# A change to a kernel

A Trainium2 kernel in raw Bass. Each change is traced through the code before it is run; then its result is given, and at the end why.

## The inputs

From the reference program:

~~~python
kernel_name = 'mk_cond_seq_d2_seqx_r4_4bc551'
~~~

The reference program's inputs, by name, type and shape:

~~~text
x: float32 [2, 1024, 288]
cond_1152: float32 [2, 288]
L0_cond_W_qkv: float32 [288, 864]
L0_cond_b_qkv: float32 [864]
L0_cond_W_proj: float32 [288, 288]
L0_cond_b_proj: float32 [288]
L0_cond_W_fc1: float32 [288, 1152]
L0_cond_b_fc1: float32 [1152]
L0_cond_W_fc2: float32 [1152, 288]
L0_cond_b_fc2: float32 [288]
L0_cond_W_ada: float32 [288, 1728]
L0_cond_b_ada: float32 [1728]
L1_cond_qkv_w: float32 [288, 864]
L1_cond_qkv_b: float32 [864]
L1_cond_proj_w: float32 [288, 288]
L1_cond_proj_b: float32 [288]
L1_cond_fc1_w: float32 [288, 1152]
L1_cond_fc1_b: float32 [1152]
L1_cond_fc2_w: float32 [1152, 288]
L1_cond_fc2_b: float32 [288]
L1_cond_ada_w: float32 [288, 1728]
L1_cond_ada_b: float32 [1728]
~~~

## The kernel

This version passes the check below. Parts that the changes do not touch are left out, as marked.

~~~python
from contextlib import ExitStack
import concourse.bass as bass
from concourse import mybir
F32 = mybir.dt.float32
F16 = mybir.dt.float16
BF16 = mybir.dt.bfloat16
ALU = mybir.AluOpType
ACT = mybir.ActivationFunctionType
AX = mybir.AxisListType
P = 128
B, L, C = 2, 1024, 288
H, D = 16, 18
FF = 4 * C
NT = B * L // P
TB = L // P
KB = 2
R = C - KB * P
EPS = 1e-6
HS, WS = 16.0, 64.0
UN = 1.0 / (HS * WS)
HG = 4
NG = B * H // HG
PARTS = 6
MR = 96
MROWS = 3 * HG
SK = PARTS * D + MROWS
# ... lines 27 to 29 left out
VW = 32
NW_QKV, NW_FC1, NW_FC2 = 3 * C, FF, C
def hidden_blocks_kernel(nc, x, cond, qkv_w, qkv_b, proj_w, proj_b, fc1_w, fc1_b, fc2_w, fc2_b,
                         ada_w, ada_b, identity, ones_rows, lo_rows, max_rows, zeros, out):
    gelus = [ACT.Gelu_apprx_tanh, ACT.Gelu]
    with ExitStack() as ctx:
        def sb(name, shape, dt=F32):
            return ctx.enter_context(nc.sbuf_tensor(name, shape, dt))
        def sem(name):
            return ctx.enter_context(nc.semaphore(name))
# ... lines 40 to 42 left out
        stacks = sb("stacks", [P, 2, 2, HG, L], BF16)
        stage = sb("stage", [P, 2, TB, HG, SK], BF16)
# ... lines 45 to 47 left out
        w_qkv = sb("w_qkv", [P, 5, NW_QKV], F16)
# ... lines 49 to 51 left out
        w_raw = sb("w_raw", [P, FF])
        w_mask = sb("w_mask", [P, FF], F16)
        ada = sb("ada", [P, B, 6, C])
# ... lines 55 to 76 left out
        cond_t = sb("cond_t", [96, 3 * B])
        silu_t = sb("silu_t", [96, 3 * B])
# ... lines 79 to 88 left out
        free2 = stacks[:].rearrange("p a m h n -> p (a m h n)")
# ... lines 90 to 92 left out
        ada_next = v_sb[:].rearrange("p t h d -> p (t h d)")[:, 0:B * 6 * C].rearrange(
            "p (b s n) -> p b s n", b=B, s=6)
        free3 = qk_sb[:].rearrange("p t n -> p (t n)")
        ada_w_sb = free3[0:96, 0:3 * 6 * C].rearrange("p (k n) -> p k n", k=3)
        ada_b_sb = free3[:, 3 * 6 * C:4 * 6 * C]
        cond_bc = free3[0:96, 4 * 6 * C:4 * 6 * C + 6 * P].rearrange("p (k n) -> p k n", n=P)
        bn_first = free3[:, 4 * 6 * C + 6 * P:4 * 6 * C + 6 * P + 6 * NT].rearrange("p (t n) -> p t n", n=6)
        ps = ctx.enter_context(nc.psum_tensor("ps", [P, 8, 512], F32))
        def bank(i):
            return ps[:, i, :]
# ... lines 103 to 108 stand in the diff
        free4 = stage[:].rearrange("p m t h s -> p (m t h s)").bitcast(F32)
        free5 = v_group[:].rearrange("p u k h d -> p (u k h d)")
        qk_prod = free2[:, 0:2 * D * H * H].bitcast(F32)
        qk_pair = free2[:, 2 * D * H * H:3 * D * H * H].bitcast(F32)
        ev_low = free4[:, 0:H // 2 * C]
        ev_high = [free4[:, H // 2 * C:H // 2 * C + H // 4 * C],
                   free5[:, 0:H // 4 * C]]
        head_s = free5[:, H // 4 * C:H // 4 * C + H * H].rearrange("p (h k) -> p h k", h=H)
        head_e = [o_cols[:, i, 0:H * H].rearrange("p (h k) -> p h k", h=H) for i in range(2)]
        head_max = o_cols[:, 0, H * H:H * H + H]
        head_sum = [o_cols[:, 0, H * H + H * (i + 1):H * H + H * (i + 2)] for i in range(2)]
        head_rec = [o_cols[:, 1, H * H + H * i:H * H + H * (i + 1)] for i in range(2)]
        turned_out = nc.dram_tensor("turned_out", (B, H, L, D), F32, kind="Internal").ap()
        qk_mult, qk_paired, qk_summed = sem("qk_mult"), sem("qk_paired"), sem("qk_summed")
        head_top, head_sub, head_exp = sem("head_top"), sem("head_sub"), sem("head_exp")
        head_total, head_inv = sem("head_total"), sem("head_inv")
# ... lines 125 to 132 stand in the diff
                                                      sem("rstd_ready"))
        xn_done = [sem(f"xn_done{i}") for i in range(3)]
        h_ready = [sem(f"h_ready{i}") for i in range(3)]
        hi_ready = [sem(f"hi_ready{i}") for i in range(3)]
        lo_ready = [sem(f"lo_ready{i}") for i in range(3)]
        turned = [sem(f"turned{i}") for i in range(3)]
# ... lines 139 to 145 stand in the diff
        scores_ready, probs_ready, pv_done = sem("scores_ready"), sem("probs_ready"), sem("pv_done")
        o_copied, o_turned, recip_done, o_ready = (sem("o_copied"), sem("o_turned"), sem("recip_done"),
                                                   sem("o_ready"))
        proj_mm, proj_y, x_mid = sem("proj_mm"), sem("proj_y"), sem("x_mid")
        fc1_mm, g_ready, g_hi, g_split = sem("fc1_mm"), sem("g_ready"), sem("g_hi"), sem("g_split")
        fc2_mm, fc2_y, fc2_g, x_new = sem("fc2_mm"), sem("fc2_y"), sem("fc2_g"), sem("x_new")
        out_done = sem("out_done")
        N_CONST = 8
        CONSTS = 16 * 4
        FULL, MIXED = 1, 6
        def weight_jobs(l):
            jobs = []
            for w, b, dst, n, done in ((qkv_w[l], qkv_b[l], w_qkv, NW_QKV, (qkv_mm, NT * l)),
                                       (proj_w[l], proj_b[l], w_proj, C, (proj_mm, NT * l)),
                                       (fc1_w[l], fc1_b[l], w_fc1, NW_FC1, (fc1_mm, 4 * FT * l))):
                for k in range(KB):
                    jobs.append(([(slice(0, P), w[k * P:(k + 1) * P, :])], n, dst[:, k, :], dst[:, KB + k, :], done))
                src = [(slice(R * i, R * i + R), w[KB * P:C, :]) for i in range(3)]
                src += [(slice(3 * R + i, 3 * R + i + 1), b.rearrange("(a n) -> a n", a=1)) for i in range(2)]
                src += [(slice(3 * R + 2, P), zeros[0:R - 2, 0:n])]
                jobs.append((src, n, dst[:, 4, :], None, done))
            fc2_v = fc2_w[l].rearrange("(f p) n -> p f n", p=P)
            for f0, f1 in ((0, 4), (4, 8), (8, 9)):
                n = (f1 - f0) * C
                jobs.append(([(slice(0, P), fc2_v[:, f0:f1, :])], n,
                             w_fc2[:, 0, f0:f1, :].rearrange("p f n -> p (f n)"),
                             w_fc2[:, 1, f0:f1, :].rearrange("p f n -> p (f n)"), (fc2_mm, NT * l)))
            return jobs
        JOBS = [weight_jobs(l) for l in range(2)]
        NJ = len(JOBS[0])
        QKV_JOBS, PROJ_JOBS, FC1_JOBS = 3, 6, 9
        ACT_JOBS = [(0, i) for i in range(QKV_JOBS)] + [(1, i) for i in range(QKV_JOBS, NJ)]
        LAG = 6
        FIRST, LAST = 8, NT
        PEELED = [n for n in range(NT + LAG + 1) if n < FIRST or n >= LAST]
        JOB_AT = {PEELED[i + 1]: QKV_JOBS + i for i in range(NJ - QKV_JOBS)}
# ... lines 182 to 190 stand in the diff
        FIRST_SIDE, END_SIDE, M_SLOT = 1, SLOTS - 2, SLOTS - 2
        side = []
        for j in range(HG):
            for i in range(2 * TB):
                if i in (4, 8) and j + 1 < HG:
                    side.append(("T", i // 4 - 1, j + 1))
                side.append(("S", j, i // 2, i % 2))
        cut = [len(side) * n // (END_SIDE - FIRST_SIDE) for n in range(END_SIDE - FIRST_SIDE + 1)]
        def slot_side(n):
            if n == 0:
                return [("T", 0, 0), ("T", 1, 0)], [], []
            if n == M_SLOT:
                return [], [], [("M",)]
            if n > M_SLOT:
                return [], [], []
            steps = side[cut[n - FIRST_SIDE]:cut[n - FIRST_SIDE + 1]]
# ... lines 207 to 212 stand in the diff
        NT_STEPS = 2 * HG
        NS_STEPS = 2 * TB * HG
        O_SLOTS = (SLOTS // QC + 1, 1)
        block = ctx.enter_context(nc.Block())
        @block.sync
        def _(sp):
            def load_ada(l):
                if l:
                    sp.wait_ge(part_step, 2 * PSTEPS * NG * l)
# ... lines 222 to 249 stand in the diff
            load_weights(0, 1, NJ)
            load_ada(1)
            load_weights(1, 0, QKV_JOBS)
            load_weights(1, QKV_JOBS, QKV_JOBS + 1)
            sp.wait_ge(fc2_y, NT)
            sp.dma_start(fc2_bias[:], fc2_b[1].rearrange("(a n) -> a n", a=1).to_broadcast([P, C])
                         ).then_inc(fc2_bias_in, 16)
            load_weights(1, QKV_JOBS + 1, NJ)
            for b in range(B):
                for t in range(TB):
                    sp.wait_ge(head_o, TB * b + t + 1)
                    sp.dma_start(turned_out[b, :, t * P:(t + 1) * P, :].rearrange("h p d -> p h d"),
                                 v_sb[:, TB * b + t, :, 0:D]).then_inc(o_stored, 16)
                sp.wait_ge(o_stored, 16 * TB * (b + 1))
                rows = turned_out[b].rearrange("h (a r) d -> (h a) (r d)", r=H).rearrange(
                    "(t p) (h d) -> p t h d", p=P, h=H)
                for t in range(TB):
                    sp.dma_start(v_sb[:, TB * b + t, :, 0:D], rows[:, t]).then_inc(o_loaded, 16)
            o_v = out.rearrange("b (t p) n -> p (b t) n", p=P)
            for c in range(4):
                sp.wait_ge(x_new, NT + 4 * c + 4)
                sp.dma_start(o_v[:, 4 * c:4 * c + 4, :], x_sb[:, 4 * c:4 * c + 4, :]).then_inc(out_done, 16)
            sp.wait_ge(out_done, 64)
        @block.gpsimd
        def _(pool):
            steps = [0]
            def chain(ins):
                steps[0] += 1
                ins.then_inc(w_step, 1)
                pool.wait_ge(w_step, steps[0])
# ... lines 280 to 286 stand in the diff
                    chain(nc.gpsimd.tensor_copy(dst_hi, w_raw[:, 0:n]))
                    if dst_lo is None:
                        chain(nc.gpsimd.tensor_scalar(w_mask[:, 0:n], dst_hi, lo_row[:, 0:1], None, ALU.mult))
                        last = nc.gpsimd.tensor_tensor(dst_hi, w_raw[:, 0:n], w_mask[:, 0:n], ALU.subtract)
                    else:
                        last = nc.gpsimd.tensor_tensor(dst_lo, w_raw[:, 0:n], dst_hi, ALU.subtract)
                    last.then_inc(w_ready, 1)
            def finish_weights(l, i):
# ... lines 295 to 303 stand in the diff
                    t = s - 6
                    pool.wait_ge(ev_mult, t + 1)
                    for i in range(2):
                        low = ev_low[:, H // 4 * C * i:H // 4 * C * (i + 1)]
                        nc.gpsimd.tensor_tensor(low, low, ev_high[i], ALU.add).then_inc(ev_paired, 1)
                if not isinstance(s, int) or s < NT:
                    pool.wait_ge(hi_ready[0], NT + s + 1)
                    nc.gpsimd.tensor_tensor(hs[u][:, 1, :], hn[u], hs[u][:, 0, :], ALU.subtract
                                            ).then_inc(lo_ready[0], 1)
                if not isinstance(s, int) or 0 <= s - 3 < NT:
# ... lines 314 to 318 left out
                    nc.gpsimd.tensor_tensor(qk_pair, qk_prod[:, 0:half], qk_prod[:, half:2 * half], ALU.add
# ... lines 320 to 324 left out
            def cut_parts(src, m, order, n):
                st = stage[:, m].rearrange("p t h s -> p (t h) s")
                src4 = src.rearrange("p t (h d) -> p t h d", d=D)
# ... lines 328 to 331 left out
                first = [order.index(i) for i in (1, 2, 3)]
# ... lines 333 to 336 left out
                nc.gpsimd.tensor_tensor(rs4, src4, z4, ALU.add).then_inc(part_step, 1)
                pool.wait_ge(part_step, PSTEPS * n + 1)
                nc.gpsimd.tensor_tensor(at(first[0]), rs, z3, ALU.add).then_inc(part_step, 1)
                pool.wait_ge(part_step, PSTEPS * n + 2)
                nc.gpsimd.tensor_tensor(rs, rs, at(first[0]), ALU.subtract).then_inc(part_step, 1)
                pool.wait_ge(part_step, PSTEPS * n + 3)
                nc.gpsimd.tensor_tensor(at(first[1]), rs, z3, ALU.add).then_inc(part_step, 1)
                pool.wait_ge(part_step, PSTEPS * n + 4)
                last = nc.gpsimd.tensor_tensor(at(first[2]), rs, at(first[1]), ALU.subtract)
                for part in range(PARTS):
# ... lines 347 to 350 left out
                    for lo, hi in pieces:
                        zeros_in = zero_col[:].unsqueeze(1).to_broadcast([P, TB * HG, hi - lo])
                        last = nc.gpsimd.tensor_tensor(at(part, lo, hi), at(f, lo, hi), zeros_in, ALU.add)
                last.then_inc(part_step, 1)
            def add_projection(l, t):
                pool.wait_ge(proj_y, NT * l + t + 1)
                nc.gpsimd.tensor_tensor(x_sb[:, t, :], x_sb[:, t, :], y_sb[:, t % 2, :], ALU.add
# ... lines 358 to 360 left out
            def group_parts(l, p, u, first_round):
# ... lines 362 to 366 left out
                else:
                    pool.wait_ge(stack_turned, NT_STEPS * n)
                for m, order in ((0, (1, 1, 2, 1, 3, 2)), (1, (1, 2, 1, 3, 1, 2))):
                    cols = bass.ds(p * (HG * D) + (1 - m) * C, HG * D)
                    cut_parts(qk_sb[:, TB * u:TB * (u + 1), cols], m, order, 2 * n + m)
                if first_round:
                    pool.wait_ge(v_ready, NT * l + TB * (u + 1))
                else:
                    pool.wait_ge(pv_done, SLOTS * (n - 1))
                nc.gpsimd.tensor_tensor(v_group[:, u, :, :, 0:D + 1],
                                        v_sb[:, TB * u:TB * (u + 1), bass.ds(p * HG, HG), :],
                                        zero_col[:].unsqueeze(1).unsqueeze(1).to_broadcast([P, TB, HG, D + 1]),
                                        ALU.add).then_inc(vg_ready, 1)
            chain(nc.gpsimd.memset(power[:], -0.5))
            chain(nc.gpsimd.memset(zero_col[:], 0.0))
# ... lines 382 to 385 left out
            for i in range(QKV_JOBS):
                finish_weights(0, i)
            for l in range(2):
                if l == 0:
# ... lines 390 to 394 left out
                    split_weights(0, QKV_JOBS, NJ)
# ... lines 396 to 421 left out
                if l == 0:
                    split_weights(1, 0, QKV_JOBS)
                def add_mlp(t):
# ... lines 425 to 429 left out
                    nc.gpsimd.tensor_tensor(x_sb[:, t, :], x_sb[:, t, :], y_sb[:, t % 2, :],
                                            ALU.add).then_inc(x_new, 1)
# ... lines 432 to 439 left out
        def _(dve):
# ... lines 441 to 453 left out
            def statistics(t, n):
# ... lines 455 to 459 left out
                nc.vector.tensor_tensor(mean_var[:, t, :], mv[:, 0, :], eps_pair[:], ALU.add
                                        ).then_inc(stat_ready, 1)
            def normalise(ph, t, u, n, k, b, s):
                nc.vector.scalar_tensor_tensor(xn[u], x_sb[:, t, :], mean_var[:, t, 0:1], ada[:, b, s + 1, :],
                                               ALU.subtract, ALU.mult).then_inc(xn_done[ph], 1)
                dve.wait_ge(rstd_ready, k + 1)
                dve.wait_ge(xn_done[ph], n + 1)
                nc.vector.scalar_tensor_tensor(hn[u], xn[u], rstd[:, bass.ds(t, 1)], ada[:, b, s, :],
                                               ALU.mult, ALU.add).then_inc(h_ready[ph], 1)
            def low_part(ph, i, n):
                dve.wait_ge(hi_ready[ph], n + 1)
                nc.vector.tensor_tensor(hs4[i][:, 1, :], hn[i % 2], hs4[i][:, 0, :], ALU.subtract
                                        ).then_inc(lo_ready[ph], 1)
            def add_ada_bias(l):
                dst = ada_next if l else ada
                dve.wait_ge(ada_in, 32 * (l + 1))
                for i in range(4 * B):
                    b, q = divmod(i, 4)
# ... lines 478 to 484 stand in the diff
                if l:
                    dve.wait_ge(x_new, NT)
                dve.wait_ge(ada_sum, 4 * B * (l + 1))
                nc.vector.tensor_scalar(ada[:, :, 0:4:3, :], src[:, :, 0:4:3, :], HS, None, ALU.mult)
                last = nc.vector.tensor_scalar(ada[:, :, 1:5:3, :], src[:, :, 1:5:3, :], 1.0, HS,
                                               ALU.add, ALU.mult)
                if l:
                    last = nc.vector.tensor_copy(ada[:, :, 2:6:3, :], src[:, :, 2:6:3, :])
                last.then_inc(ada_ready, 1)
# ... lines 494 to 497 left out
            def reduce_scores(g, k, bk):
                j, i = divmod(k, 2 * TB)
                dve.wait_ge(max_mm, NS_STEPS * g + k + 1)
                nc.vector.reduce_max(row_max[:, j, i // 2, i % 2:i % 2 + 1], bank(bk), AX.X
                                     ).then_inc(max_done, 1)
            def split_maxima(g):
# ... lines 504 to 512 left out
                nc.vector.tensor_tensor(rest, neg, at[:, :, :, 0], ALU.subtract).then_inc(split_done, 1)
# ... lines 514 to 516 left out
                nc.vector.tensor_tensor(at[:, :, :, 2], rest, at[:, :, :, 1], ALU.subtract
                                        ).then_inc(parts_ready, 1)
            def place_maxima(g, par, bk):
                dve.wait_ge(max_turned, g + 1)
                for j in range(HG):
                    nc.vector.tensor_copy(stacks[MR:MR + MROWS, par, 1, j, :],
                                          bank16(bk, BF16)[MR:MR + MROWS, :]).then_inc(max_row, 1)
            def normalise_o(g, p, u, c, bk):
                o = bank(bk).rearrange("p (k d) -> p k d", d=VW)
                dve.wait_ge(o_turned, QC * g + c + 1)
                nc.vector.reciprocal(o_recip[:, c].unsqueeze(2), o[:, :, D:D + 1]).then_inc(recip_done, 1)
                dve.wait_ge(recip_done, QC * g + c + 1)
                t0, n = TB * u + TB // QC * c, TB // QC
                nc.vector.tensor_tensor(
                    v_sb[:, t0:t0 + n, bass.ds(p * HG, HG), 0:D],
                    o[:, :, 0:D].rearrange("p (t h) d -> p t h d", h=HG),
                    o_recip[:, c].rearrange("p (t h) -> p t h", h=HG).unsqueeze(3).to_broadcast([P, n, HG, D]),
# ... lines 534 to 544 stand in the diff
                        if done == NS_STEPS:
                            split_maxima(g)
                    elif step[0] == "M":
                        place_maxima(g, par, side_bank(bk))
                    bk += 1
                return bk, done
            def attention_half(l, p, u, bk, with_side, first):
                g, done = NG * l + 2 * p + u, 0
                for n in range(SLOTS):
                    if n == O_SLOTS[0]:
                        normalise_o(g, p, u, 0, side_bank(bk))
                        bk += 1
                    if n == O_SLOTS[1] and not first:
                        normalise_o(g - 1, p if u else p - 1, 1 - u, 1, side_bank(bk))
# ... lines 559 to 562 left out
            def attention():
                bk, done = 0, 0
                for n in range(SLOTS):
# ... lines 566 to 573 left out
                normalise_o(NG - 1, HG - 1, 1, 1, side_bank(bk))
            def take_projection(l, t, u, peeled):
# ... lines 576 to 579 left out
                nc.vector.scalar_tensor_tensor(y_sb[:, u, :], bank(2 + u)[:, 0:C], UN, ada[:, t // TB, 2, :],
                                               ALU.mult, ALU.mult).then_inc(proj_y, 1)
            def proj_low(l, t, u):
                dve.wait_ge(hi_ready[1], NT * l + t + 1)
                nc.vector.scalar_tensor_tensor(hs[u][:, 1, :].rearrange("p (h d) -> p h d", d=D),
                                               v_sb[:, t, :, 0:D], HS,
                                               hs[u][:, 0, :].rearrange("p (h d) -> p h d", d=D),
                                               ALU.mult, ALU.subtract).then_inc(lo_ready[1], 1)
            def proj_step(l, s, u):
# ... lines 589 to 602 left out
                if inside(5):
                    nc.vector.bn_aggr(mv[:, 0, :], bn[:, 0, :]).then_inc(stat_agg, 1)
                    dve.wait_ge(stat_agg, n + 1)
                    nc.vector.tensor_tensor(mean_var[:, s - 5, :], mv[:, 0, :], eps_pair[:], ALU.add
# ... lines 607 to 609 left out
            def mlp_chunk(l, c, last):
                for f in range(FT):
                    n = FT * (4 * l + c) + f
                    if not last and f % 2 == 0:
# ... lines 614 to 619 left out
                    nc.vector.scalar_tensor_tensor(gs[:, f, 1, :], g_sb[f % 2], HS, gs[:, f, 0, :],
                                                   ALU.mult, ALU.subtract).then_inc(g_split, 1)
                for i in range(4 + 2):
                    if i < 4:
# ... lines 624 to 627 left out
                        nc.vector.scalar_tensor_tensor(y_sb[:, i % 2, :], bank(4 + i % 2)[:, 0:C], UN,
                                                       fc2_bias[:], ALU.mult, ALU.add).then_inc(fc2_y, 1)
# ... lines 630 to 642 left out
            def subtract_maxima(t):
                sums = bank(6)[:, 0:H * H].rearrange("p (h k) -> p h k", h=H)
# ... lines 645 to 649 left out
                nc.vector.tensor_tensor(head_s, sums, head_max.unsqueeze(2).to_broadcast([P, H, H]),
                                        ALU.subtract).then_inc(head_sub, 1)
            def weigh_v(t, u):
# ... lines 653 to 655 left out
                nc.vector.tensor_reduce(head_sum[u], head_e[u], AX.X, ALU.add).then_inc(head_total, 1)
                def part(dst, k0, k1):
                    n = k1 - k0
                    return nc.vector.tensor_tensor(
                        dst.rearrange("p (k h d) -> p k h d", k=n, h=H),
# ... lines 661 to 671 left out
            def normalise_heads(t, u):
                dve.wait_ge(head_inv, t + 1)
                dve.wait_ge(ev_summed, t + 1)
                nc.vector.tensor_tensor(v_sb[:, t, :, 0:D], bank(7)[:, 0:C].rearrange("p (h d) -> p h d", d=D),
# ... lines 676 to 684 left out
                    multiply_qk(s - 3)
                if inside(4):
                    subtract_maxima(s - 4)
                if inside(5):
                    weigh_v(s - 5, 1 - u)
                if inside(6):
                    normalise_heads(s - 6, u)
            def spread_cond():
                nc.vector.tensor_copy(cond_bc, silu_t[:].unsqueeze(2).to_broadcast([96, 3 * B, P])
# ... lines 694 to 700 stand in the diff
            for t in range(NT):
                nc.vector.bn_aggr(mean_var[:, t, :], bn_first[:, t, :]).then_inc(stat_agg, 1)
            dve.wait_ge(stat_agg, NT)
            nc.vector.tensor_scalar(mean_var[:, :, 1:2], mean_var[:, :, 1:2], EPS, None, ALU.add
                                    ).then_inc(stat_ready, NT)
            add_ada_bias(0)
            for l in range(2):
                scale_ada(l)
                if l == 0:
# ... lines 710 to 741 left out
                        i = (0, 1, None, 2, 3)[t - NT]
                        mlp_normalise(l, i, i)
                dve.wait_ge(fc2_bias_in, 16 * (l + 1))
                low_part(2, 3, NT * l + 3)
                mlp_chunk(l, 0, False)
                if l == 0:
                    add_ada_bias(1)
                with dve.Fori(1, 3) as c:
                    mlp_chunk(l, c, False)
# ... lines 751 to 757 stand in the diff
                src, n, dst_hi, dst_lo, (done, count) = JOBS[l][i]
                def chain(ins):
# ... lines 760 to 770 stand in the diff
                def inside(lag):
                    return not isinstance(s, int) or 0 <= s - lag < NT
                if inside(0):
                    high_part(0, u, NT + s, 2)
                if inside(2):
                    take_qkv(1, s - 2, u)
                if inside(0):
                    take_hT(0, u, NT + s, hT[u])
                if inside(4):
# ... lines 780 to 786 left out
            for i in range(QKV_JOBS):
                scale_weights(0, i)
            def high_part(ph, i, n, gap):
# ... lines 790 to 792 left out
                nc.scalar.activation(hs4[i][:, 0, :], hn[i % 2], ACT.Copy).then_inc(hi_ready[ph], 1)
            def take_hT(ph, u, n, dst):
                act.wait_ge(turned[ph], n + 1)
                nc.scalar.activation(dst, bank16(u, F16)[:, 0:5 * P].rearrange("p (k n) -> p k n", k=5),
                                     ACT.Copy).then_inc(hT_ready[ph], 1)
            def take_qkv(l, t, u):
                act.wait_ge(qkv_mm, NT * l + t + 1)
                nc.scalar.activation(qk_sb[:, t, 0:C], bank(2 + 2 * u)[:, 0:C], ACT.Copy, scale=UN * D ** -0.5)
                k = ps[:, 2 + 2 * u:4 + 2 * u, :].rearrange("p b n -> p (b n)")[:, C:C + 2 * (512 - C)]
                nc.scalar.activation(qk_sb[:, t, C:2 * C].rearrange("p (x n) -> p x n", x=2),
                                     k.rearrange("p (x n) -> p x n", x=2)[:, :, 0:C // 2], ACT.Copy, scale=UN
                                     ).then_inc(qk_ready, 1)
                nc.scalar.activation(v_sb[:, t, :, 0:D], bank(3 + 2 * u)[:, C // 2:HALF].rearrange(
                    "p (h d) -> p h d", d=D), ACT.Copy, scale=UN).then_inc(v_ready, 1)
            def qkv_tile(l, t, u, peeled):
                high_part(0, u, NT * l + t, 0 if peeled and l == 0 else 2)
                if not peeled:
                    take_qkv(l, t - 2, u)
                take_hT(0, u, NT * l + t, hT[u])
# ... lines 812 to 822 stand in the diff
                return bk, k
            def exponents(g, n, first, u_first, after_first):
                s = SLOTS * g + n
                if not first:
                    act.wait_ge(pv_done, s - 1)
                for pair in range(2):
                    if pair and n == KT:
                        copy_o(g, 0, u_first)
                    if pair and n == 0 and not u_first:
# ... lines 832 to 837 left out
            def copy_o(g, c, first):
                act.wait_ge(pv_done, SLOTS * g + KT * (c + 1))
                if not first:
                    act.wait_ge(o_turned, QC * (g - 1) + c + 1)
                nc.scalar.activation(o_cols[:, c, :], bank(6), ACT.Copy).then_inc(o_copied, 1)
            def attention_half(l, p, u, bk, with_side, first):
                g, k = NG * l + 2 * p + u, 0
                for n in range(SLOTS):
# ... lines 846 to 851 left out
            def attention():
                bk, k = 0, 0
                for n in range(SLOTS):
# ... lines 855 to 863 left out
            def proj_step(l, s, u):
                if not isinstance(s, int) or s < NT:
                    if not isinstance(s, int) or l or s > 1:
                        act.wait_ge(turned[1], NT * l + s - 1)
                    nc.scalar.activation(hs[u][:, 0, :].rearrange("p (h d) -> p h d", d=D), v_sb[:, s, :, 0:D],
                                         ACT.Copy, scale=HS).then_inc(hi_ready[1], 1)
                if not isinstance(s, int) or s:
                    take_hT(1, 1 - u, NT * l + s - 1, hT[1 - u])
            def mlp_chunk(l, c, last):
                t1 = 4 * (c + 1)
                for f in range(FT):
# ... lines 875 to 878 left out
                    nc.scalar.activation(g_sb[f % 2], bank(2 + f % 2), gelus[l], scale=UN).then_inc(g_ready, 1)
# ... lines 880 to 882 left out
                    nc.scalar.activation(gs[:, f, 0, :], g_sb[f % 2], ACT.Copy, scale=HS).then_inc(g_hi, 1)
                    if not last and f % 2 == 1:
                        high_part(2, f // 2, NT * l + t1 + f // 2, 4)
                if not last:
# ... lines 887 to 932 left out
        def _(pe):
            def turn(ph, u, n, first, parts=None, banks=2):
# ... lines 935 to 937 left out
                at = bank16(u, F16)
# ... lines 939 to 943 left out
                for i, part in enumerate((both[:, 0, KB * P:C], both[:, 1, KB * P:C], both[:, 0, KB * P:C],
                                          ones_blk[:])):
                    mm = nc.tensor.transpose(at[R * i:R * (i + 1), 4 * P:5 * P], part, ident16[:])
                mm.then_inc(turned[ph], 1)
            PRODUCTS = [(0, 0), (2, 0), (0, 2), (1, 1), (3, 1), (1, 3), (4, 4)]
            def qkv_mms(l, t, u, first):
# ... lines 950 to 953 left out
                for i, (a, w) in enumerate(PRODUCTS):
                    for o in range(2):
                        mm = nc.tensor.matmul(bank(2 + 2 * u + o)[:, 0:HALF], hT[u][:, a, :],
                                              w_qkv[:, w, o * HALF:(o + 1) * HALF],
                                              start=(i == 0), stop=(i == len(PRODUCTS) - 1))
                mm.then_inc(qkv_mm, 1)
            def head_step(s, u):
# ... lines 961 to 964 left out
                if inside(6):
# ... lines 966 to 968 left out
                    for k in range(H // 2):
                        if k % (H // 4) == 0:
                            pe.wait_ge(ev_paired, 2 * t + 1 + k // (H // 4))
                        mm = nc.tensor.matmul(bank(7)[:, 0:C], ident[:], ev_low[:, k * C:(k + 1) * C],
                                              start=(k == 0), stop=(k == H // 2 - 1))
                    mm.then_inc(ev_summed, 1)
                if inside(0):
                    turn(0, u, NT + s, isinstance(s, int) and s < 2)
                if inside(3):
                    t = s - 3
                    if not isinstance(s, int) or t:
                        pe.wait_ge(head_sub, t)
                    pe.wait_ge(qk_paired, t + 1)
                    for d in range(D // 2):
# ... lines 983 to 988 stand in the diff
                if step[0] == "T":
                    _, m, j = step
                    k = count["T"]
                    if k == 0:
                        pe.wait_ge(part_step, 2 * PSTEPS * (g + 1))
                    for t in range(TB):
                        mm = nc.tensor.transpose(bank16(bk, BF16)[0:SK, t * P:(t + 1) * P],
# ... lines 996 to 1012 stand in the diff
                    count["S"] += 1
                    return max_done, NS_STEPS * g + k + 1
                pe.wait_ge(parts_ready, g + 1)
                for t in range(TB):
                    mm = nc.tensor.transpose(bank16(bk, BF16)[MR:MR + MROWS, t * P:(t + 1) * P],
                                             max_parts[:, t, :], identb[:])
                mm.then_inc(max_turned, 1)
                return max_row, HG * (g + 1)
            def scores(g, u, n, pair, first):
                c, kt = divmod(n, KT)
                s = SLOTS * g + n
# ... lines 1024 to 1027 left out
                for j in (2 * pair, 2 * pair + 1):
                    mm = nc.tensor.matmul(bank(2 + j), stacks[0:SK, u, 0, j, kt * P:(kt + 1) * P],
                                          stacks[0:SK, u, 1, j, c * 512:(c + 1) * 512], start=True, stop=True)
                mm.then_inc(scores_ready, 1)
            def weigh(g, u, n, first):
                c, kt = divmod(n, KT)
                pe.wait_ge(probs_ready, 2 * (SLOTS * g + n) + 2)
# ... lines 1035 to 1038 left out
                for j in range(HG):
                    mm = nc.tensor.matmul(bank(6)[VW * j:VW * (j + 1), :], v_group[:, u, kt, j, :],
                                          probs[:, n % 2, j, :], start=(kt == 0), stop=(kt == KT - 1))
                mm.then_inc(pv_done, 1)
            def turn_o(g, c, bk, freed):
# ... lines 1044 to 1046 left out
                for q in range(TB // QC):
                    mm = nc.tensor.transpose(bank(bk)[:, q * P:(q + 1) * P], o_cols[:, c, q * P:(q + 1) * P],
                                             ident[:])
                mm.then_inc(o_turned, 1)
                return o_ready, QC * g + c + 1
            def attention_half(l, p, u, bk, recent, with_side, last, first):
                g, count = NG * l + 2 * p + u, {"T": 0, "S": 0}
                def side(steps, bk):
                    for step in steps:
                        freed = side_step(g + 1, 1 - u, step, count, side_bank(bk), recent.pop(0))
# ... lines 1057 to 1059 left out
                for n in range(SLOTS):
                    before, between, after = slot_side(n) if with_side else ([], [], [])
                    if n == O_SLOTS[0]:
                        recent.append(turn_o(g, 0, side_bank(bk), recent.pop(0)))
                        bk += 1
                    if n == O_SLOTS[1] and not first:
                        recent.append(turn_o(g - 1, 1, side_bank(bk), recent.pop(0)))
                        bk += 1
                    bk = side(before, bk)
                    if n < SLOTS - 1:
# ... lines 1070 to 1074 left out
                    else:
                        if not last:
                            scores(g + 1, 1 - u, 0, 0, False)
                        weigh(g, u, n, first)
                        if not last:
                            scores(g + 1, 1 - u, 0, 1, False)
                return bk
            def attention():
                bk, count = 0, {"T": 0, "S": 0}
                recent = [(hT_ready[0], NT - 1), (hT_ready[0], NT), (ada_sum, 4 * B)]
                for n in range(SLOTS):
                    for step in steps_of(n):
                        recent.append(side_step(0, 0, step, count, side_bank(bk), recent.pop(0)))
# ... lines 1088 to 1103 left out
                turn_o(NG - 1, 1, side_bank(bk), recent.pop(0))
            def proj_mms(l, t, u, first):
# ... lines 1106 to 1109 left out
                for i, (a, w) in enumerate(PRODUCTS):
                    mm = nc.tensor.matmul(bank(2 + u)[:, 0:C], hT[u][:, a, :], w_proj[:, w, :],
                                          start=(i == 0), stop=(i == len(PRODUCTS) - 1))
                mm.then_inc(proj_mm, 1)
            def proj_step(l, s, u):
                if not isinstance(s, int) or s > 1:
                    proj_mms(l, s - 2, u, isinstance(s, int) and s < 4)
                turn(1, u, NT * l + s, isinstance(s, int) and s < 2)
            def mlp_chunk(l, c, last):
                pe.wait_ge(hT_ready[2], NT * l + 4 * (c + 1))
                for f in range(FT):
# ... lines 1121 to 1123 left out
                    for i, (a, w) in enumerate(PRODUCTS):
                        mm = nc.tensor.matmul(bank(2 + f % 2), w_fc1[:, w, f * P:(f + 1) * P], h2T[:, a, :],
                                              start=(i == 0), stop=(i == len(PRODUCTS) - 1))
                    mm.then_inc(fc1_mm, 1)
                if not last:
                    for i in range(4):
                        turn(2, MLP_BANKS[i], NT * l + 4 * (c + 1) + i, False, hs4[i], 4)
                pe.wait_ge(g_split, FT * (4 * l + c + 1))
                for i in range(4):
# ... lines 1133 to 1135 left out
                    for f in range(FT):
                        for a, w in ((0, 0), (1, 0), (0, 1)):
                            mm = nc.tensor.matmul(bank(4 + i % 2)[:, 0:C], gs[:, f, a, i * P:(i + 1) * P],
                                                  w_fc2[:, w, f, :], start=(f == 0 and (a, w) == (0, 0)),
                                                  stop=(f == FT - 1 and (a, w) == (0, 1)))
                    mm.then_inc(fc2_mm, 1)
            def conditioning(l):
                pe.wait_ge(cond_ready, l + 1)
                pe.wait_ge(ada_in, 32 * (l + 1))
                if l:
# ... lines 1146 to 1155 stand in the diff
            pe.wait_ge(const_ready, 1)
            conditioning(0)
            for l in range(2):
# ... lines 1159 to 1164 stand in the diff
                    qkv_mms(l, 0, 0, True)
                    turn(0, 0, 2, False)
                    qkv_mms(l, 1, 1, True)
                    turn(0, 1, 3, False)
                    with pe.Fori(2, TB) as i:
                        for u in range(2):
                            qkv_mms(l, 2 * i + u - 2, u, False)
                            turn(0, u, 2 * i + u, False)
                    for u in range(2):
                        qkv_mms(l, NT - 2 + u, u, False)
                    attention()
                else:
                    pe.wait_ge(w_ready, NJ + QKV_JOBS)
# ... lines 1178 to 1182 left out
                    for s in range(LAST, NT + LAG + 1):
                        head_step(s, s % 2)
                        for n in early_proj(s):
                            if n == 0:
                                pe.wait_ge(w_ready, NJ + PROJ_JOBS)
# ... lines 1188 to 1198 left out
                for i in range(4):
                    turn(2, MLP_BANKS[i], NT * l + i, l == 0, hs4[i], 4)
                pe.wait_ge(w_ready, NJ * (l + 1))
                mlp_chunk(l, 0, False)
                if l == 0:
                    conditioning(1)
                    pe.wait_ge(ada_sum, 4 * B * 2)
# ... lines 1206 to 1213 left out
def kernel(**inputs):
# ... lines 1215 to 1238 left out
    out = nc.dram_tensor("out_0", (B, L, C), F32, kind="ExternalOutput").ap()
# ... lines 1240 to 1242 left out
~~~

## The check

Each version is built for the chip and then run in the instruction-level simulator with its race detector on. The run must end, and the outputs must be finite and agree with the reference within bounds. A version can fail by a data race, a semaphore race, a deadlock, NaN or inf, wrong values, a read of memory that it has not written, or a refusal by the build. The simulator fills memory that was never written with NaN and refuses most reads of bytes that still belong to an earlier tile. The race detector takes semaphore waits and drains, with what follows from them, as order. Queue order serves between TensorE's matmuls and transposes, except in the row-tile case below; on another engine it does not order a compute instruction's write after an earlier compute instruction's read, whatever the distance. It also counts as data races, when nothing orders them, two engines on one PSUM bank and 32-partition quadrant, reads included; two matmuls from different row tiles of one tiling mode into one bank and quadrant; and two Pool instructions in which different Q7 cores both read or both write the same 16 partitions, the cores being counted from each operand's start partition. A wait on an engine's compute instruction covers its earlier compute instructions. Most reads of SBUF or PSUM bytes last written under another tensor's name are refused, padding included.

## Change 1, to the kernel above

~~~diff
--- before.py
+++ after.py
@@ -103,6 +103,8 @@
         HALF = 3 * C // 2
         def bank16(i, dt):
             return ps[:, i, :].bitcast(dt)
+        def ada_bank(l, i):
+            return 6 + i % 2 if l else i
         MLP_BANKS = (0, 1, 6, 7)
         def side_bank(i):
             return (0, 1, 7)[i % 3]
@@ -125,8 +127,9 @@
         ev_mult, ev_paired, ev_summed, head_o = sem("ev_mult"), sem("ev_paired"), sem("ev_summed"), sem("head_o")
         o_stored, o_loaded = sem("o_stored"), sem("o_loaded")
         const_in, const_ready = sem("const_in"), sem("const_ready")
-        x_in, ada_in, fc2_bias_in = sem("x_in"), sem("ada_in"), sem("fc2_bias_in")
+        x_in, cond_in, ada_in, fc2_bias_in = sem("x_in"), sem("cond_in"), sem("ada_in"), sem("fc2_bias_in")
         w_in, w_ready, w_step, w_scaled = sem("w_in"), sem("w_ready"), sem("w_step"), sem("w_scaled")
+        w_first = [sem(f"w_first{i}") for i in range(3)]
         silu_ready, cond_ready = sem("silu_ready"), sem("cond_ready")
         ada_mm, ada_sum, ada_ready = sem("ada_mm"), sem("ada_sum"), sem("ada_ready")
         stat_raw, stat_agg, stat_ready, rstd_ready = (sem("stat_raw"), sem("stat_agg"), sem("stat_ready"),
@@ -139,7 +142,7 @@
         hT_ready = [sem(f"hT_ready{i}") for i in range(3)]
         qkv_mm, qk_ready, v_ready = sem("qkv_mm"), sem("qk_ready"), sem("v_ready")
         part_step, vg_ready = sem("part_step"), sem("vg_ready")
-        stack_turned, stack_ready, stack_first = sem("stack_turned"), sem("stack_ready"), sem("stack_first")
+        stack_turned, stack_by_act, stack_by_dve = sem("stack_turned"), sem("stack_by_act"), sem("stack_by_dve")
         max_mm, max_done, neg_done, split_done = (sem("max_mm"), sem("max_done"), sem("neg_done"),
                                                   sem("split_done"))
         parts_ready, max_turned, max_row = sem("parts_ready"), sem("max_turned"), sem("max_row")
@@ -182,9 +185,15 @@
         def early_proj(s):
             first = NT + 2
             return (2 * (s - first), 2 * (s - first) + 1) if first <= s < first + TB // 2 else ()
+        def raw(l, i):
+            if (l, i) in ACT_JOBS[1:QKV_JOBS]:
+                return stacks[:].rearrange("p a m h n -> p (a m h n)").bitcast(F32)[:, NW_QKV * (i - 1):NW_QKV * i]
+            return w_raw[:, 0:JOBS[l][i][1]]
         def loaded(l, i):
-            jobs = (JOBS[0] + JOBS[1])[0:NJ * l + i + 1]
-            return 16 * sum(len(job[0]) for job in jobs)
+            if (l, i) in ACT_JOBS[0:QKV_JOBS]:
+                return w_first[i], 16 * len(JOBS[l][i][0])
+            jobs = (JOBS[0] + JOBS[1])[QKV_JOBS:NJ * l + i + 1]
+            return w_in, 16 * sum(len(job[0]) for job in jobs)
         def scaled(l, i):
             return sum(2 + (JOBS[a][b][3] is None) for a, b in ACT_JOBS[0:ACT_JOBS.index((l, i)) + 1])
         SLOTS = 2 * KT
@@ -207,6 +216,8 @@
             between, after = (len(steps) + 1) // 4, len(steps) // 2
             before = len(steps) - between - after
             return steps[:before], steps[before:before + between], steps[before + between:]
+        BY_DVE = [(0, 0), (1, 0)]
+        TURNS = [step[1:] for n in range(SLOTS) for step in sum(slot_side(n), []) if step[0] == "T"]
         def steps_of(n):
             return sum(slot_side(n), [])
         PSTEPS = 5
@@ -222,28 +233,27 @@
                 sp.dma_start(ada_w_sb, ada_w[l].rearrange("(k p) n -> p k n", p=96)).then_inc(ada_in, 16)
                 sp.dma_start(ada_b_sb, ada_b[l].rearrange("(a n) -> a n", a=1).to_broadcast([P, 6 * C])
                              ).then_inc(ada_in, 16)
+            with nc.allow_non_contiguous_dma(reason="576 numbers"):
+                for b in range(B):
+                    sp.dma_start(cond_t[:].rearrange("p (k b) -> p k b", b=B)[:, :, b],
+                                 cond[b].rearrange("(k p) -> p k", p=96)).then_inc(cond_in, 16)
             sp.dma_start(ident[:], identity).then_inc(const_in, 16)
             sp.dma_start(ones_raw[:], ones_rows).then_inc(const_in, 16)
             sp.dma_start(max_raw[:], max_rows).then_inc(const_in, 16)
             sp.dma_start(lo_row[:], lo_rows).then_inc(const_in, 16)
-            with nc.allow_non_contiguous_dma(reason="576 numbers"):
-                for b in range(B):
-                    sp.dma_start(cond_t[:].rearrange("p (k b) -> p k b", b=B)[:, :, b],
-                                 cond[b].rearrange("(k p) -> p k", p=96)).then_inc(x_in, 16)
             load_ada(0)
             x_v = x.rearrange("b (t p) n -> p (b t) n", p=P)
             for q in range(4):
                 sp.dma_start(x_sb[:, 4 * q:4 * q + 4, :], x_v[:, 4 * q:4 * q + 4, :]).then_inc(x_in, 16)
             def load_weights(l, lo, hi):
                 for i in range(lo, hi):
-                    if NJ * l + i:
+                    if NJ * l + i >= QKV_JOBS:
                         sp.wait_ge(w_ready, NJ * l + i)
                     for rows, src in JOBS[l][i][0]:
-                        n = JOBS[l][i][1]
-                        dst = w_raw[rows, 0:n]
+                        dst = raw(l, i)[rows, :]
                         if len(src.shape) == 3:
                             dst = dst.rearrange("p (f n) -> p f n", n=C)
-                        sp.dma_start(dst, src).then_inc(w_in, 16)
+                        sp.dma_start(dst, src).then_inc(loaded(l, i)[0], 16)
             load_weights(0, 0, 1)
             sp.dma_start(fc2_bias[:], fc2_b[0].rearrange("(a n) -> a n", a=1).to_broadcast([P, C])
                          ).then_inc(fc2_bias_in, 16)
@@ -280,7 +290,7 @@
             def split_weights(l, first, end):
                 for i in range(first, end):
                     src, n, dst_hi, dst_lo, (done, count) = JOBS[l][i]
-                    pool.wait_ge(w_in, loaded(l, i))
+                    pool.wait_ge(*loaded(l, i))
                     if l:
                         pool.wait_ge(done, count)
                     chain(nc.gpsimd.tensor_scalar(w_raw[:, 0:n], w_raw[:, 0:n], WS, None, ALU.mult))
@@ -295,9 +305,9 @@
                 _, n, dst_hi, dst_lo, _ = JOBS[l][i]
                 pool.wait_ge(w_scaled, scaled(l, i))
                 if dst_lo is None:
-                    last = nc.gpsimd.tensor_tensor(dst_hi, w_raw[:, 0:n], w_mask[:, 0:n], ALU.subtract)
+                    last = nc.gpsimd.tensor_tensor(dst_hi, raw(l, i), w_mask[:, 0:n], ALU.subtract)
                 else:
-                    last = nc.gpsimd.tensor_tensor(dst_lo, w_raw[:, 0:n], dst_hi, ALU.subtract)
+                    last = nc.gpsimd.tensor_tensor(dst_lo, raw(l, i), dst_hi, ALU.subtract)
                 last.then_inc(w_ready, 1)
             def head_step(s, u):
                 if not isinstance(s, int) or 0 <= s - 6 < NT:
@@ -478,7 +488,7 @@
                     cols = slice(q * 6 * C // 4, (q + 1) * 6 * C // 4)
                     dve.wait_ge(ada_mm, 4 * B * l + i + 1)
                     nc.vector.tensor_tensor(dst[:, b].rearrange("p s n -> p (s n)")[:, cols],
-                                            bank(6 + i % 2)[:, 0:6 * C // 4], ada_b_sb[:, cols], ALU.add
+                                            bank(ada_bank(l, i))[:, 0:6 * C // 4], ada_b_sb[:, cols], ALU.add
                                             ).then_inc(ada_sum, 1)
             def scale_ada(l):
                 src = ada_next if l else ada
@@ -534,11 +544,11 @@
                     ALU.mult).then_inc(o_ready, 1)
             def side_slot(g, par, n, bk, done):
                 for step in steps_of(n):
-                    if step[0] == "T" and step[2] == 0:
-                        k = NT_STEPS * g + step[1] + 1
-                        dve.wait_ge(stack_turned, k)
-                        nc.vector.tensor_copy(stacks[0:SK, par, step[1], 0, :], bank16(side_bank(bk), BF16)[0:SK, :]
-                                              ).then_inc(stack_first, 1)
+                    if step[0] == "T" and step[1:] in BY_DVE:
+                        _, m, j = step
+                        dve.wait_ge(stack_turned, NT_STEPS * g + TURNS.index((m, j)) + 1)
+                        nc.vector.tensor_copy(stacks[0:SK, par, m, j, :], bank16(side_bank(bk), BF16)[0:SK, :]
+                                              ).then_inc(stack_by_dve, 1)
                     elif step[0] == "S":
                         reduce_scores(g, done, side_bank(bk))
                         done += 1
@@ -694,7 +704,7 @@
                                       ).then_inc(cond_ready, 1)
             dve.wait_ge(silu_ready, 1)
             spread_cond()
-            dve.wait_ge(x_in, 16 * 6)
+            dve.wait_ge(x_in, 16 * 4)
             for t in range(NT):
                 nc.vector.bn_stats(bn_first[:, t, :], x_sb[:, t, :]).then_inc(stat_raw, 1)
             dve.wait_ge(stat_raw, NT)
@@ -751,7 +761,7 @@
                 mlp_chunk(l, 3, True)
         @block.scalar
         def _(act):
-            act.wait_ge(x_in, 16 * 6)
+            act.wait_ge(cond_in, 16 * B)
             nc.scalar.activation(silu_t[:], cond_t[:], ACT.Silu).then_inc(silu_ready, 1)
             steps = [0]
             def scale_weights(l, i):
@@ -760,11 +770,11 @@
                     steps[0] += 1
                     ins.then_inc(w_scaled, 1)
                     act.wait_ge(w_scaled, steps[0])
-                act.wait_ge(w_in, loaded(l, i))
+                act.wait_ge(*loaded(l, i))
                 if l:
                     act.wait_ge(done, count)
-                chain(nc.scalar.activation(w_raw[:, 0:n], w_raw[:, 0:n], ACT.Copy, scale=WS))
-                chain(nc.scalar.activation(dst_hi, w_raw[:, 0:n], ACT.Copy))
+                chain(nc.scalar.activation(raw(l, i), raw(l, i), ACT.Copy, scale=WS))
+                chain(nc.scalar.activation(dst_hi, raw(l, i), ACT.Copy))
                 if dst_lo is None:
                     chain(nc.scalar.activation(w_mask[:, 0:n], dst_hi, ACT.Copy, scale=lo_row[:, 0:1]))
             def head_step(s, u):
@@ -812,11 +822,11 @@
             def take_stack(g, par, step, k, bk):
                 act.wait_ge(stack_turned, NT_STEPS * g + k + 1)
                 nc.scalar.activation(stacks[0:SK, par, step[1], step[2], :], bank16(bk, BF16)[0:SK, :],
-                                     ACT.Copy).then_inc(stack_ready, 1)
+                                     ACT.Copy).then_inc(stack_by_act, 1)
             def side_slot(g, par, n, bk, k):
                 for step in steps_of(n):
                     if step[0] == "T":
-                        if step[2]:
+                        if step[1:] not in BY_DVE:
                             take_stack(g, par, step, k, side_bank(bk))
                         k += 1
                     bk += 1
@@ -983,6 +993,9 @@
                         mm = nc.tensor.matmul(bank(6)[:, 0:H * H], ident[:], qk_pair[:, d * H * H:(d + 1) * H * H],
                                               start=(d == 0), stop=(d == D // 2 - 1))
                     mm.then_inc(qk_summed, 1)
+            def stack_taken(g, m, j):
+                mine = [turn for turn in TURNS if (turn in BY_DVE) == ((m, j) in BY_DVE)]
+                return (stack_by_dve if (m, j) in BY_DVE else stack_by_act), len(mine) * g + mine.index((m, j)) + 1
             def side_step(g, par, step, count, bk, freed):
                 sem_freed, value = freed
                 pe.wait_ge(sem_freed, value)
@@ -996,17 +1009,13 @@
                                                  stage[:, m, t, j, :], identb[:])
                     mm.then_inc(stack_turned, 1)
                     count["T"] += 1
-                    if j == 0:
-                        return stack_first, 2 * g + m + 1
-                    return stack_ready, (NT_STEPS - 2) * g + k - 1
+                    return stack_taken(g, m, j)
                 if step[0] == "S":
                     _, j, t, half = step
                     k = count["S"]
                     if k % (2 * TB) == 0:
-                        if j == 0:
-                            pe.wait_ge(stack_first, 2 * (g + 1))
-                        else:
-                            pe.wait_ge(stack_ready, (NT_STEPS - 2) * g + 2 * j)
+                        for m in range(2):
+                            pe.wait_ge(*stack_taken(g, m, j))
                     nc.tensor.matmul(bank(bk), stacks[0:SK, par, 1, j, t * P:(t + 1) * P],
                                      stacks[0:SK, par, 0, j, half * 512:(half + 1) * 512],
                                      start=True, stop=True).then_inc(max_mm, 1)
@@ -1146,10 +1155,10 @@
                     pe.wait_ge(hT_ready[2], 8)
                 for i in range(4 * B):
                     b, q = divmod(i, 4)
-                    if i > 1:
+                    if l and i > 1:
                         pe.wait_ge(ada_sum, 4 * B * l + i - 1)
                     for k in range(3):
-                        mm = nc.tensor.matmul(bank(6 + i % 2)[:, 0:6 * C // 4], cond_bc[:, k * B + b, :],
+                        mm = nc.tensor.matmul(bank(ada_bank(l, i))[:, 0:6 * C // 4], cond_bc[:, k * B + b, :],
                                               ada_w_sb[:, k, q * 6 * C // 4:(q + 1) * 6 * C // 4],
                                               start=(k == 0), stop=(k == 2))
                     mm.then_inc(ada_mm, 1)
@@ -1159,6 +1168,7 @@
                 if l:
                     pe.wait_ge(fc2_y, NT * l)
                 if l == 0:
+                    pe.wait_ge(ada_sum, 4 * B)
                     turn(0, 0, 0, True)
                     turn(0, 1, 1, True)
                     pe.wait_ge(w_ready, QKV_JOBS)
~~~

### Trace

1. The hunks in order.
- `ada_bank(l, i)`: PSUM bank `i` for l=0, 6 or 7 for l=1.
- New semaphores `cond_in`, `w_first[0..2]`; `stack_ready`/`stack_first` become `stack_by_act`/`stack_by_dve`.
- `raw(l, i)`: jobs (0,1) and (0,2) move from `w_raw` into an F32 view of `stacks`; `loaded` returns a (semaphore, value) pair.
- `BY_DVE`, `TURNS`: lists of turn steps.
- SP: the cond DMAs move first, onto `cond_in`; the first three weight loads lose their `w_ready` wait.
- Pool: `loaded` is unpacked; `finish_weights` reads `raw`.
- DVE: the bank of the ada add; stack copies selected by `BY_DVE`; `x_in` target 64.
- ACT: waits on `cond_in`, scales `raw`, renamed increment.
- PE: `stack_taken`, the l=0 ada waits dropped, one `ada_sum` wait added before the first turns.

2. Ada banks. The expression parses as `(6 + i % 2) if l else i`. For l=0, i runs 0..7, so eight matmul groups go to eight distinct banks, 432 fp32 each, below 512. DVE waits `ada_mm >= i + 1` before reading bank i, while PE is by then on bank i+1 or later. No bank is rewritten inside the loop, so dropping the l=0 wait leaves no reuse. For l=1 the wait is `8 + i - 1`, unchanged.

3. Does the first turn hit bank 0 while DVE still reads it? `pe.wait_ge(ada_sum, 4 * B)` stands before `turn(0, 0, 0, True)`, and 8 is the total of l=0. Banks 2 to 5 for `qkv_mms` and bank 6 for `weigh` come later on PE and are covered too. Could that wait hang? DVE needs `silu_ready`, `x_in` and `ada_in`, then `ada_mm` up to 8; PE gives all eight first. No turn is needed by DVE before that point, so there is no cycle.

4. cond and x. `cond_in` gets two DMAs, 32, and ACT waits 16*B = 32. `x_in` gets four, 64, and DVE waits 64. The full count is awaited in both cases, as the Trainium skill's DMA page requires. ACT loses its knowledge that x has landed, but its printed inputs are `hn`, PSUM, weights and `v_sb`, not `x_sb`.

5. First weight loads. ACT_JOBS[0:3] is (0,0), (0,1), (0,2). Job 0 lands in `w_raw`; jobs 1 and 2 in F32 columns 0:864 and 864:1728 of `stacks`. `stacks` holds 2*2*4*1024 bf16 = 32768 bytes, or 8192 fp32, so the slices fit. DMAs per job are 1, 1 and 6, so the waits are 16, 16 and 96, each on its own semaphore. Job 2 fills rows 0:96, 96:98 and 98:128 (the zeros), so every partition is written before ACT reads it.

6. The `w_in` sums start at job 3: value 16 for (0,3), and the slice `[3 : 12*l + i + 1]` counts exactly the loads sent to `w_in`. Job 3 still waits `w_ready >= 3`, so `w_raw` is free of job 0's Pool read. Each later load waits on the previous job, so no early DMA can fill a count.

7. ACT can now run ahead of Pool. `w_scaled` reaches 2, 4, 7, and `finish_weights` waits 2, 4, 7. ACT scales disjoint regions; `w_mask` is first written in job 2. Pool's next write of it, in job 5, comes after a load that waited on `w_ready`.

8. Who else uses the first 3456 bf16 columns of `stacks`? `qk_prod` covers 0:9216, in the layer-1 `head_step`. That step also keeps `hs`, `hn` and `hT` live, so those do not share the range. Attention copies write it after `stack_turned`, which follows PE's `pe.wait_ge(w_ready, QKV_JOBS)` and the qkv products, hence after Pool's reads. The view is a bitcast of the same tensor, so no foreign name appears.

9. Stack turns. `TURNS` runs (0,0), (1,0), (0,1), (1,1) and so on to (1,3): eight entries. DVE waits 8g+1 and 8g+2, as before. `stack_taken` gives 2g+1, 2g+2 for j=0. For j=1 it gives 6g+1, 6g+2, equal to the old `(NT_STEPS - 2) * g + k - 1` at k=2, 3; the last j=3 gives 6g+6. ACT skips `BY_DVE` and still counts k for every T. The two S waits cover both operands.

10. Removed waits. SP formerly waited `w_ready` 1 and 2 before loading jobs 1 and 2. That also ordered job 2's scaling on ACT after whatever Pool had awaited before its first finish. Does anything depend on it? ACT reads `scale=lo_row[:, 0:1]` in job 2, and `lo_row` arrives on `const_in`. The ACT lines printed before that read wait on `cond_in`, `w_first` and `w_scaled`, not on `const_in` itself. The Trainium skill's DMA page says that two DMAs on one engine and queue are not ordered.

11. Whether ACT waits on `const_in` is decided by the left-out lines between `if inside(4):` in ACT's `head_step` and `for i in range(QKV_JOBS):`; an ACT constant wait could stand there. Where Pool awaits `const_in` is also left out. The printed lines do not establish that the old order was only transitive, so the point stays open as the one risk.

12. Legality. ACT and Pool operands are SBUF, F32 in and F16 out, as with `w_raw`; partitions start at 0 throughout, so no Q7 core mismatch arises. The DMA destination is sliced by partition in dim 0.

13. Weighing. Counts, banks and buffer lifetimes close. The riskiest new access is the `stacks` staging, closed by `pe.wait_ge(w_ready, QKV_JOBS)` ahead of the stack turns. The remaining doubt is a data race on `lo_row`, should nothing order ACT's read after `const_in`. No printed line proves it, so the forecast is a pass with that reservation.

Verdict before the run: it passes the check (chance of passing: 69 in 100).

### Result

The version passed the check.

## Why change 1 passed

A near version failed with a semaphore race:

~~~text
SemaphoreRace: Activation (I-3851) waits for semaphore $120 w_in >= 16, which can be met by SP (I-64) (incremented it to 16) and also by SP (I-72) (incremented it to 128): on hardware the wait may pass after either.
~~~

From that version to this one:

~~~diff
--- before.py
+++ after.py
@@ -130,4 +130,5 @@
         x_in, cond_in, ada_in, fc2_bias_in = sem("x_in"), sem("cond_in"), sem("ada_in"), sem("fc2_bias_in")
         w_in, w_ready, w_step, w_scaled = sem("w_in"), sem("w_ready"), sem("w_step"), sem("w_scaled")
+        w_first = [sem(f"w_first{i}") for i in range(3)]
         silu_ready, cond_ready = sem("silu_ready"), sem("cond_ready")
         ada_mm, ada_sum, ada_ready = sem("ada_mm"), sem("ada_sum"), sem("ada_ready")
@@ -190,6 +191,8 @@
             return w_raw[:, 0:JOBS[l][i][1]]
         def loaded(l, i):
-            jobs = (JOBS[0] + JOBS[1])[0:NJ * l + i + 1]
-            return 16 * sum(len(job[0]) for job in jobs)
+            if (l, i) in ACT_JOBS[0:QKV_JOBS]:
+                return w_first[i], 16 * len(JOBS[l][i][0])
+            jobs = (JOBS[0] + JOBS[1])[QKV_JOBS:NJ * l + i + 1]
+            return w_in, 16 * sum(len(job[0]) for job in jobs)
         def scaled(l, i):
             return sum(2 + (JOBS[a][b][3] is None) for a, b in ACT_JOBS[0:ACT_JOBS.index((l, i)) + 1])
@@ -251,5 +254,5 @@
                         if len(src.shape) == 3:
                             dst = dst.rearrange("p (f n) -> p f n", n=C)
-                        sp.dma_start(dst, src).then_inc(w_in, 16)
+                        sp.dma_start(dst, src).then_inc(loaded(l, i)[0], 16)
             load_weights(0, 0, 1)
             sp.dma_start(fc2_bias[:], fc2_b[0].rearrange("(a n) -> a n", a=1).to_broadcast([P, C])
@@ -288,5 +291,5 @@
                 for i in range(first, end):
                     src, n, dst_hi, dst_lo, (done, count) = JOBS[l][i]
-                    pool.wait_ge(w_in, loaded(l, i))
+                    pool.wait_ge(*loaded(l, i))
                     if l:
                         pool.wait_ge(done, count)
@@ -768,5 +771,5 @@
                     ins.then_inc(w_scaled, 1)
                     act.wait_ge(w_scaled, steps[0])
-                act.wait_ge(w_in, loaded(l, i))
+                act.wait_ge(*loaded(l, i))
                 if l:
                     act.wait_ge(done, count)
~~~

The likeliest break was the early loads. With `if NJ * l + i >= QKV_JOBS:`, SP no longer waits on `w_ready` between jobs 0, 1 and 2, so their 1 + 1 + 6 = 8 DMAs can be in flight together. In the kernel before the change, `if NJ * l + i:` kept each load behind the Pool's finish of the job before.

The near version dropped that wait and kept all eight on `w_in`. Its message says `w_in >= 16` can be met by I-64 and also by I-72, whose increment reaches 128 = 8 × 16; I-64 is likely job 0's load and I-72 job 2's last.

The rule comes from the message, and the Trainium skill's DMA page agrees: engines finish independently, so DMAs in flight on one semaphore can fill a count before the awaited one has landed.

Here `return w_first[i], 16 * len(JOBS[l][i][0])` gives each early job its own semaphore, with targets 16, 16 and 96 that are its full totals. The DMA increments `loaded(l, i)[0]` and ACT waits with `act.wait_ge(*loaded(l, i))`. `w_in` begins at job 3, where each load again waits on `w_ready`.

On a chip. No chip run of this version is shown, and a pass in the simulator leaves that open.

The trace in hindsight. Steps 5 and 6 decided it: targets 16, 16 and 96, "each on its own semaphore", and later loads that wait on the previous job. Step 13 ranked the `stacks` staging and `lo_row` higher and did not name this risk.

Step 1 is false: "the first three weight loads lose their `w_ready` wait". Job 0 had none under `if NJ * l + i:`; two loads, jobs 1 and 2, lose theirs, as step 10 says. Step 4's list of ACT's printed inputs is short: `cond_t`, `g_sb` and `lo_row` are read too, though `x_sb` is not. Step 12's "F32 in and F16 out" is not exact: ACT's first scaling writes `raw(l, i)` back in F32, and Pool's second operand, `dst_hi` or `w_mask`, is F16.

Step 8's "so those do not share the range" rests on left-out declarations. Steps 10 and 11 left `lo_row` open on left-out lines; the clean run shows no such race in this version, though the ordering line is not printed.

To carry over. When a wait that spaced out DMA loads is removed, list the loads now in flight together and check that no two of these that are awaited separately share a semaphore, unless the increments that a wait does not count are ordered after that wait or after the increments it counts, and that each wait's count includes the full total of its own load.
